# A change to a kernel

A Trainium2 kernel in Tile. Each change is traced through the code before it is run; then its result is given, and at the end why.

## The inputs

From the reference program:

~~~python
kernel_name = 'mk_gnn_resnorm_d1_gnn_128_55a191'
def setup_inputs(seed: int = 0):
    np.random.seed(seed)
    _w = jnp.asarray
    def _rec_inputs():
        import jax
        import jax.numpy as jnp
        _gk = jax.random.key(seed)
        x = -1.785e-05 + 0.08841 * jax.random.normal(jax.random.fold_in(_gk, 1), (50000, 128), jnp.float32)
        _s = jax.random.randint(jax.random.fold_in(_gk, 2), (400000,), 0, 50000, jnp.int32)
        _d = jax.random.randint(jax.random.fold_in(_gk, 3), (400000,), 0, 50000, jnp.int32)
        _loop = jnp.arange(50000, dtype=jnp.int32)
        src = jnp.concatenate([_s, _d, _loop])
        dst = jnp.concatenate([_d, _s, _loop])
        _o = jnp.argsort(dst, stable=True)
        src = src[_o]
        dst = dst[_o]
        edge_type_16 = jax.random.randint(jax.random.fold_in(_gk, 12), (850000,), 0, 16, jnp.int32)
        return x, src, dst, edge_type_16
    x, src, dst, edge_type_16 = _rec_inputs()
    def _L0_gnn_setup():
        import jax, jax.numpy as jnp
        import numpy as np
        N_ENT = 50000
        N_REL = 16
        N_BASES = 8
        H_DIM = 128
        N_EDGES = 800000
        def _rgcn_layer(h, src, dst, rel, basis, w_comp, loop_w, bias):
            W = jnp.einsum('rb,bio->rio', w_comp, basis)
            seg = dst.astype(jnp.int32) * N_REL + rel.astype(jnp.int32)
            agg = jax.ops.segment_sum(h[src], seg, num_segments=N_ENT * N_REL)
            agg = agg.reshape(N_ENT, N_REL, -1)
            msg = jnp.einsum('nri,rio->no', agg, W)
            out = msg + h @ loop_w + bias
            return jax.nn.relu(out)
        key = jax.random.key(seed)
        ks = jax.random.split(key, 12)
        s = 1.0 / np.sqrt(H_DIM)
        inp = {'entity_emb': jax.random.normal(ks[0], (N_ENT, H_DIM), jnp.float32) * s, 'basis1': jax.random.normal(ks[1], (N_BASES, H_DIM, H_DIM), jnp.float32) * s, 'w_comp1': jax.random.normal(ks[2], (N_REL, N_BASES), jnp.float32) * (1.0 / np.sqrt(N_BASES)), 'loop_w1': jax.random.normal(ks[3], (H_DIM, H_DIM), jnp.float32) * s, 'bias1': jnp.zeros((H_DIM,), jnp.float32), 'basis2': jax.random.normal(ks[4], (N_BASES, H_DIM, H_DIM), jnp.float32) * s, 'w_comp2': jax.random.normal(ks[5], (N_REL, N_BASES), jnp.float32) * (1.0 / np.sqrt(N_BASES)), 'loop_w2': jax.random.normal(ks[6], (H_DIM, H_DIM), jnp.float32) * s, 'bias2': jnp.zeros((H_DIM,), jnp.float32), 'src': jax.random.randint(ks[7], (N_EDGES,), 0, N_ENT, jnp.int32), 'dst': jax.random.randint(ks[8], (N_EDGES,), 0, N_ENT, jnp.int32), 'rel_type': jax.random.randint(ks[9], (N_EDGES,), 0, N_REL, jnp.int32)}
        return inp
    _L0_gnn_all = _L0_gnn_setup()
    _L0_gnn_in = {k: v for k, v in _L0_gnn_all.items() if k in ('basis1', 'w_comp1', 'loop_w1', 'bias1', 'basis2', 'w_comp2', 'loop_w2', 'bias2', )}
    del _L0_gnn_all
    return {
        "x": x,
        "src": src,
        "dst": dst,
        "edge_type_16": edge_type_16,
        "L0_gnn_basis1": _L0_gnn_in["basis1"],
        "L0_gnn_w_comp1": _L0_gnn_in["w_comp1"],
        "L0_gnn_loop_w1": _L0_gnn_in["loop_w1"],
        "L0_gnn_bias1": _L0_gnn_in["bias1"],
        "L0_gnn_basis2": _L0_gnn_in["basis2"],
        "L0_gnn_w_comp2": _L0_gnn_in["w_comp2"],
        "L0_gnn_loop_w2": _L0_gnn_in["loop_w2"],
        "L0_gnn_bias2": _L0_gnn_in["bias2"],
    }
~~~

## The kernel

This version passes the check below. Parts that the changes do not touch are left out, as marked.

~~~python
from contextlib import ExitStack
import concourse.bass as bass
import concourse.tile as tile
from concourse import mybir
from concourse._compat import with_exitstack
from concourse.bass import ds
F32 = mybir.dt.float32
I32 = mybir.dt.int32
BF16 = mybir.dt.bfloat16
U8 = mybir.dt.uint8
U16 = mybir.dt.uint16
AF = mybir.ActivationFunctionType
OP = mybir.AluOpType
AX = mybir.AxisListType
PSUM = bass.MemoryType.PSUM
DRAM = bass.MemoryType.DRAM
P = 128
EPR = 850000
ROW = 10
WN = 12
K = P // WN
S = K * WN
RUN = 672
HALF = K // 2
LIVE = HALF * P
BITS = 6
LK = 64
LBITS = 10
FETCH = 2
AT = 8
PER = 5
Q = AT // 2
BANK = 512
WEIGHTS = AT * PER * 8
BITS_AT_ONCE = BANK - WEIGHTS - WN
GATHERS = 5
J = 4
NEAR = 128
BATCH = 4
LAG = BATCH + 2
EPS = 1e-5
def divisor(n, most):
    return max(d for d in range(1, most + 1) if n % d == 0)
@with_exitstack
def tile_rgcn_resnorm(
    ctx: ExitStack,
    tc: tile.TileContext,
    x: bass.AP,
    edges: bass.AP,
    row_last: bass.AP,
    basis1: bass.AP,
# ... lines 52 to 59 left out
):
    nc = tc.nc
    N, D = x.shape
    NR, NB = w_comp1.shape
    E = edges.shape[1] // 3
    R, M = -(-E // RUN), E - N
    C = -(-M // (K * P))
    NG = -(-R // P)
    GN, NGR = J * P, -(-N // (J * P))
    T = P // NR // 2
    ROWS = list(range(0, 2 * C, P)) if 2 * C <= P else [0, *range(P - 8, 2 * C, P)]
    NP = NG * P * LIVE
    def needed(j):
        end = min(2 * C, ROWS[j + 1] if j + 1 < len(ROWS) else 2 * C) * LIVE
        return min(NG - 1, -(-(end + LIVE) * E // (M * RUN * P)) - 1) if j else 0
    assert D == P and N >= P and edges.shape[0] == 1 and AT * NR == P and PER * NB * WN <= BANK and AT * PER * NB == WEIGHTS and PER == HALF and S <= P and C >= 4 and M > 0 and N % C == 0 and N % J == 0 and J * D == BANK and C % BATCH == 1 and C > 4 * BATCH and RUN - LK // 2 == LIVE and 2 * C <= NG * P and N <= 1 << 16 and E % ROW == 0
    full, rest = divmod(N, P)
    U = divisor(full, 15)
    assert E < 1 << 24 and 2 * N < 1 << 24
    dram = ctx.enter_context(tc.tile_pool(name="dram", bufs=1, space=DRAM))
    H1 = dram.tile([N, D], F32, name="H1")
    FULL = dram.tile([2 * NP, 2], F32, name="FULL")
    REL = dram.tile([2 * C, LIVE], U8, name="REL")
    NL = -(-(N + LK) // GN) * GN
    LREL = dram.tile([2 * NL, 1], I32, name="LREL")
    consts = ctx.enter_context(tc.tile_pool(name="consts", bufs=1))
    ps_c = ctx.enter_context(tc.tile_pool(name="ps_c", bufs=1, space=PSUM))
    col = consts.tile([P, P], F32, name="col")
    nc.gpsimd.iota(col, pattern=[[1, P]], base=0, channel_multiplier=0, allow_small_or_imprecise_dtypes=True)
    part = consts.tile([P, 1], F32, name="part")
    nc.gpsimd.iota(part, pattern=[[0, 1]], base=0, channel_multiplier=1, allow_small_or_imprecise_dtypes=True)
    ident = consts.tile([P, P], F32, name="ident")
    nc.vector.tensor_scalar(ident, col, part, None, op0=OP.is_equal)
    fixed = ps_c.tile([P, BANK], F32, name="fixed")
    grid = fixed[:, WEIGHTS : WEIGHTS + WN]
    nc.vector.tensor_copy(grid, col[:, :WN])
    eps = consts.tile([P, 1], F32, name="eps")
    nc.vector.memset(eps, EPS)
    COMP, BASIS, LOOP, BIAS, EACH = [], [], [], [], []
    its_rel = consts.tile([P, 1], F32, name="its_rel")
    its_rel1 = consts.tile([P, 1], F32, name="its_rel1")
    def weighed():
        steps = consts.tile([P, AT - 1], F32, name="steps")
# ... lines 103 to 105 left out
        passed = consts.tile([P, AT - 1], F32, name="passed")
        nc.vector.tensor_scalar(passed, steps, part, None, op0=OP.is_le)
        its_tile = consts.tile([P, 1], F32, name="its_tile")
# ... lines 109 to 111 left out
        one_tile = consts.tile([P, AT], F32, name="one_tile")
# ... lines 113 to 115 left out
        ):
            bs = consts.tile([P, NB, D], F32, name=f"basis{n}")
            nc.scalar.dma_start(bs, basis.rearrange("b i o -> i b o"))
            BASIS.append(bs)
            wc = consts.tile([P, NR, NB], F32, name=f"comp{n}")
# ... lines 121 to 124 left out
            lw = consts.tile([P, D], F32, name=f"loop{n}")
            nc.scalar.dma_start(lw, loop_w)
            LOOP.append(lw)
            b = consts.tile([P, D], F32, name=f"bias{n}")
            nc.scalar.dma_start(b, bass.AP(tensor=bias.tensor, offset=bias.offset, ap=[[0, P], [1, D]]))
            BIAS.append(b)
            ec = consts.tile([P, NB], F32, name=f"ec{n}")
            nc.scalar.dma_start(
                ec, bass.AP(tensor=w_comp.tensor, offset=w_comp.offset, ap=[[0, AT], [NB, NR], [1, NB]])
            )
            each = consts.tile([P, AT, NB], F32, name=f"each{n}")
            nc.vector.tensor_tensor(
                each,
                ec[:, None, :].to_broadcast([P, AT, NB]),
                one_tile[:, :, None].to_broadcast([P, AT, NB]),
                op=OP.mult,
            )
            EACH.append(each)
    ps_a = ctx.enter_context(tc.tile_pool(name="ps_a", bufs=2, space=PSUM))
    ps_o = ctx.enter_context(tc.tile_pool(name="ps_o", bufs=3, space=PSUM))
    ps_n = ctx.enter_context(tc.tile_pool(name="ps_n", bufs=2, space=PSUM))
    def gather(to, of, idx):
        return nc.gpsimd.indirect_dma_start(
            out=to, out_offset=None, in_=of, in_offset=bass.IndirectOffsetOnAxis(ap=idx, axis=0)
        )
    def turned(h, m, sb):
        tp = ps_o.tile([P, BANK], F32, name="po")
        nc.tensor.transpose(tp[:, :m], h, ident[:m, :m])
        hT = sb.tile([P, P], F32, name="hT")
        nc.scalar.copy(hT[:, :m], tp[:, :m])
        return hT[:, :m]
    def column(j, first, ap):
        return bass.AP(tensor=edges.tensor, offset=edges.offset + j * E + first, ap=ap)
    rows = [consts.tile([P, K, D], F32, name=f"g{i}") for i in range(GATHERS)]
    src = consts.tile([P, 2 * C * HALF], I32, name="src")
    key = consts.tile([P, 2 * C * HALF], U8, name="key")
    node4 = consts.tile([P, C], F32, name="node4")
    which = consts.tile([P, C, J], U8, name="which")
    col4 = consts.tile([P, P], F32, name="col4")
    nc.gpsimd.iota(col4, pattern=[[J, P]], base=0, channel_multiplier=0, allow_small_or_imprecise_dtypes=True)
    first_of = consts.tile([1, C], F32, name="first_of")
    apart_by = consts.tile([P, 1], F32, name="apart_by")
    bad = consts.tile([1, 1], I32, name="bad")
    squares = consts.tile([P, NG], F32, name="squares")
    odd = consts.tile([P, 1], F32, name="odd")
    picked = consts.tile([P, 5 * NG + len(ROWS) + 2], F32, name="picked")
    ones = consts.tile([P, P], F32, name="ones")
    place = consts.tile([P, RUN], F32, name="place")
    bit = fixed[:, WEIGHTS + WN :].bitcast(I32)
    spread = [consts.tile([HALF, S], F32, name=f"spread{h}") for h in range(2)]
    within = consts.tile([P, 1], F32, name="within")
    odd_i = consts.tile([P, 1], I32, name="odd_i")
# ... lines 177 to 184 left out
    def set_up(pool):
        for h in range(2):
# ... lines 187 to 193 left out
            ahead = pool.tile([HALF, S], F32, name="ahead")
            nc.vector.tensor_scalar(ahead, spread[h], 0.0, None, op0=OP.is_ge)
            nc.vector.scalar_tensor_tensor(spread[h], spread[h], float(WN), ahead, op0=OP.is_lt, op1=OP.mult)
        later = pool.tile([HALF, 1], F32, name="later")
        nc.vector.tensor_scalar(later, part[:HALF], float(HALF), None, op0=OP.add)
        po = ps_o.tile([P, BANK], F32, name="po")
        nc.tensor.matmul(po[:S, :1], spread[0], part[:HALF], start=True, stop=False)
        nc.tensor.matmul(po[:S, :1], spread[1], later, start=False, stop=True)
        nc.vector.scalar_tensor_tensor(within[:S], po[:S, :1], float(-WN), part[:S], op0=OP.mult, op1=OP.add)
        yield
        none = pool.tile([P, NL // P], I32, name="none")
# ... lines 205 to 207 left out
        yield
    def read(j, to, first, step, length):
        whole = max(0, min(P, (E - length - first) // step + 1))
        at = j * E + first
        if whole:
            nc.sync.dma_start(
                to[:whole], bass.AP(tensor=edges.tensor, offset=edges.offset + at, ap=[[step, whole], [1, length]])
            )
        for row in range(whole, P):
            left = min(E - first - row * step, length)
            if left > 0:
                nc.sync.dma_start(
                    to[row : row + 1, :left],
                    bass.AP(tensor=edges.tensor, offset=edges.offset + at + row * step, ap=[[left, 1], [1, left]]),
                )
    def closed_up(word, low, last, bits, wanted=None):
        for b in range(bits):
            step = 1 << b
            end = last - step
            if wanted is not None:
                end = min(end, wanted + (1 << bits) - (2 << b))
            for a in range(0, end, BITS_AT_ONCE):
                k = min(BITS_AT_ONCE, end - a)
                nc.vector.tensor_scalar(
                    bit[:, :k], word[:, a + step : a + step + k], 1 << low + b, None, op0=OP.bitwise_and
# ... lines 233 to 235 left out
    def runs(g, pool, asked):
        r0 = g * P
        m = min(P, R - r0)
        word = pool.tile([P, RUN], I32, name="word")
        d_i = pool.tile([P, RUN + 1], I32, name="d_i")
        r_i = pool.tile([P, RUN], I32, name="r_i")
# ... lines 242 to 249 left out
        s_i = pool.tile([P, RUN], I32, name="s_i")
# ... lines 251 to 257 left out
        first = pool.tile([P, 1], F32, name="run_first")
        nc.vector.tensor_copy(first, d_i[:, 0:1])
        k_f = pool.tile([P, RUN], F32, name="k_f")
        nc.vector.tensor_scalar(k_f, d_i[:, :RUN], first, None, op0=OP.subtract)
        filled = nc.scalar.copy(quarters[:, :, 3], r_i)
        loop = pool.tile([P, RUN], F32, name="loop_f")
        nc.vector.tensor_tensor(loop, d_i[:, 1:], d_i[:, :RUN], op=OP.subtract)
        nc.vector.scalar_tensor_tensor(quarters[:, :, 2], loop, 0.0, k_f, op0=OP.is_equal, op1=OP.mult)
        loops = pool.tile([P, 1], F32, name="loops")
        nc.vector.tensor_tensor(loops, d_i[:, RUN:], d_i[:, 0:1], op=OP.subtract)
        taken = pool.tile([P, 1], F32, name="taken")
        if ends:
            nc.vector.tensor_scalar(taken, part, float(m - 1), float(RUN), op0=OP.is_lt, op1=OP.mult)
            some = pool.tile([P, 1], F32, name="some")
            nc.vector.tensor_scalar(
                some, part, float(m - 1), float(min(RUN, E - (r0 + m - 1) * RUN)), op0=OP.is_equal, op1=OP.mult
            )
            nc.vector.tensor_add(taken, taken, some)
            nc.vector.tensor_tensor(taken, taken, loops, op=OP.subtract)
        else:
            nc.vector.tensor_scalar(taken, loops, -1.0, float(RUN), op0=OP.mult, op1=OP.add)
        to = pool.tile([P, 1], F32, name="to")
        nc.vector.scalar_tensor_tensor(to, part, float(RUN), first, op0=OP.mult, op1=OP.subtract)
        nc.vector.tensor_scalar(to, to, float(r0 * RUN), 0.0, op0=OP.add, op1=OP.max)
        to_i = pool.tile([P, 1], I32, name="to_i")
        nc.vector.scalar_tensor_tensor(to_i, to, float(NP - LIVE), apart_by, op0=OP.min, op1=OP.add)
        full = pool.tile([P, LIVE, 2], F32, name="full")
        nc.vector.memset(full, 0.0)
# ... lines 286 to 291 left out
        real = pool.tile([P, LIVE], F32, name="real")
        nc.vector.tensor_scalar(real, place[:, :LIVE], taken, None, op0=OP.is_lt)
        nc.vector.tensor_tensor(full[:, :, 0], halves[:, :LIVE, 0], real, op=OP.mult)
        both = pool.tile([P, LIVE], F32, name="both")
# ... lines 296 to 325 left out
        before = [ROWS[j + 1] for j in range(len(ROWS) - 1) if needed(j) < g]
# ... lines 327 to 334 left out
    def loops_of(g, pool, m, d_i, k_f, r_i, loop, loops, asked):
        word = pool.tile([P, RUN], I32, name="l_word")
# ... lines 337 to 343 left out
        rel = pool.tile([P, LK], I32, name="l_rel")
# ... lines 345 to 347 left out
        to = pool.tile([P, 1], I32, name="l_to")
        nc.vector.scalar_tensor_tensor(to, odd, float(NL), d_i[:, 0:1], op0=OP.mult, op1=OP.add)
        yield
        nc.vector.tensor_scalar(picked[0:1, 5 * g + 4 : 5 * g + 5], d_i[0:1, 0:1], float(asked()), None, op0=OP.is_ge)
        nc.gpsimd.indirect_dma_start(
            out=LREL,
            out_offset=bass.IndirectOffsetOnAxis(ap=to[:m], axis=0),
            in_=rel[:m],
            in_offset=None,
        )
        yield
    def rows_of(j, pool):
        r0 = ROWS[j]
        m = (ROWS[j + 1] if j + 1 < len(ROWS) else 2 * C) - r0
        parts = [pool.tile([P, LIVE, 2], F32, name=name) for name in ("full", "parts")]
        for h in range(2):
# ... lines 364 to 369 left out
        srcf = pool.tile([P, LIVE], F32, name="both")
        nc.vector.tensor_tensor(srcf[:m], parts[0][:m, :, 0], parts[1][:m, :, 0], op=OP.add)
        node = pool.tile([P, RUN], I32, name="word")[:, :LIVE]
# ... lines 373 to 375 left out
        def put(of, to):
            at = to[:, r0 * HALF : (r0 + m) * HALF].rearrange("e (r k) -> e k r", k=HALF)
            for k0 in range(0, HALF, BANK // P):
                n = min(BANK // P, HALF - k0)
                tp = ps_a.tile([P, BANK], F32, name="pa")
                for k in range(n):
                    nc.tensor.transpose(
                        tp[:, k * P : k * P + m], of[:m, (k0 + k) * P : (k0 + k + 1) * P], ident[:m, :m]
                    )
                t = tp[:, : n * P].rearrange("e (k r) -> e k r", r=P)[:, :, :m]
                if to is src:
                    placed = nc.vector.tensor_scalar(at[:, k0 : k0 + n, :], t, float(N - 1), None, op0=OP.min)
                else:
                    placed = nc.scalar.copy(at[:, k0 : k0 + n, :], t)
            return placed
        placed = put(srcf, src)
        begin = pool.tile([P, HALF], F32, name="begin")
        tiles = halves[:m, :, 0].rearrange("p (k e) -> p k e", e=P)
        nc.vector.tensor_copy(begin[:m], tiles[:, :, 0])
        keyf = pool.tile([P, RUN], I32, name="l_word").bitcast(F32)[:, :LIVE]
        nc.vector.tensor_tensor(
            keyf[:m].rearrange("p (k e) -> p k e", e=P),
            tiles,
            begin[:m, :, None].to_broadcast([m, HALF, P]),
            op=OP.subtract,
        )
        if (r0 + m) * LIVE > M:
            last = pool.tile([P, 1], F32, name="last")
# ... lines 404 to 406 left out
            beyond = pool.tile([P, LIVE], F32, name="real")
# ... lines 408 to 411 left out
        rel8 = pool.tile([P, LIVE], U8, name="rel8")
# ... lines 413 to 417 left out
        po = ps_o.tile([P, BANK], F32, name="po")
        nc.tensor.transpose(po[:HALF, :m], begin[:m], ident[:m, :m])
        offs = pool.tile([HALF, P], F32, name="offs")
        nc.scalar.copy(offs[:, :m], po[:HALF, :m])
        c0, cs = r0 // 2, m // 2
        half = offs[:, :m].rearrange("k (c h) -> k c h", h=2)
        nc.vector.tensor_copy(first_of[:, c0 : c0 + cs], half[0:1, :, 0])
        yield
        po = ps_o.tile([P, BANK], F32, name="po")
        for h in range(2):
            nc.tensor.matmul(po[:S, :cs], spread[h], half[:, :, h], start=h == 0, stop=h == 1)
        at_i = pool.tile([P, P // 2], I32, name="at_i")
        nc.vector.tensor_scalar(at_i[:S, :cs], po[:S, :cs], within[:S], None, op0=OP.add)
        j_i = pool.tile([P, P // 2], I32, name="j_i")
        nc.vector.tensor_scalar(j_i[:S, :cs], at_i[:S, :cs], J - 1, None, op0=OP.bitwise_and)
# ... lines 433 to 451 left out
    def count_up(pool):
        last = 5 * NG + len(ROWS)
        off = pool.tile([1, C], F32, name="off_all")
        even = pool.tile([1, C], F32, name="even")
# ... lines 456 to 473 left out
        pick = pool.tile([P, 2], F32, name="pick")
        nc.vector.tensor_reduce(pick[:, 0:1], squares, AX.X, OP.add)
        nc.vector.tensor_reduce(pick[:, 1:2], picked, AX.X, OP.add)
        total = ps_o.tile([P, BANK], F32, name="po")
        nc.tensor.matmul(total[:1, :2], ones[:, 0:1], pick, start=True, stop=True)
        off = pool.tile([1, 2], F32, name="off2")
# ... lines 480 to 484 left out
    def normed(t, k, m, to, sb):
        st = sb.tile([P, k, 6], F32, name="st")
        mv = sb.tile([P, k, 2], F32, name="mv")
        for j in range(k):
            nc.vector.bn_stats(st[:m, j, :], t[:, j, :])
            nc.vector.bn_aggr(mv[:m, j, :], st[:m, j, :])
        sd = sb.tile([P, k], F32, name="sd")
        nc.scalar.activation(sd[:m], mv[:m, :, 1], AF.Sqrt, bias=eps[:m])
        yield
        rs = sb.tile([P, k], F32, name="rs")
        nc.vector.reciprocal(rs[:m], sd[:m])
        nm = sb.tile([P, k], F32, name="nm")
        nc.vector.scalar_tensor_tensor(nm[:m], mv[:m, :, 0], -1.0, rs[:m], op0=OP.mult, op1=OP.mult)
        yield
        for j in range(k):
            nc.scalar.activation(to[:, j, :], t[:, j, :], AF.Identity, bias=nm[:m, j : j + 1], scale=rs[:m, j : j + 1])
    def chunked():
        with (
            tc.tile_pool(name="pr", bufs=1) as pr,
            tc.tile_pool(name="hp", bufs=2) as hp,
            tc.tile_pool(name="sb", bufs=3) as sb,
        ):
            def ks(c):
                return min(K, -(-M // P) - c * K)
            ALONE = C - BATCH - 1
            def nodes(g):
                return min(GN, N - g * GN) // J
            def first(g):
                return max(0, -(-(g * GN - NEAR) // (N // C)) - 1)
            def final(g):
                return min(C - 1, ((g + 1) * GN - 1 + NEAR) // (N // C))
            def of_group(of, g):
                return of[g * GN : g * GN + nodes(g) * J, :].rearrange("(p j) d -> p j d", j=J)
            def weights(c, n):
                m = min(AT, 2 * (C - c)) * NR
                rel = hp.tile([P, LIVE], U8, name="rel")
                nc.sync.dma_start(
                    rel[:m],
                    bass.AP(
                        tensor=REL.tensor, offset=REL.offset + 2 * c * LIVE, ap=[[LIVE, m // NR], [0, NR], [1, LIVE]]
                    ),
                )
                is_rel = hp.tile([P, LIVE], F32, name="is_rel", bufs=1)
                nc.vector.tensor_scalar(is_rel[:m], rel[:m], its_rel[:m], None, op0=OP.is_equal)
                yield
                pm = fixed[:, :WEIGHTS]
                of = pm.rearrange("e (t j) -> e t j", t=AT)
                for j in range(PER):
                    nc.tensor.matmul(
                        of[:, :, j * NB : (j + 1) * NB],
                        is_rel[:m, j * P : (j + 1) * P],
                        EACH[n][:m],
                        start=True,
                        stop=True,
                    )
                yield pm.rearrange("e (t b) -> e t b", b=NB)
            def loop_weights(g, n):
                few = min(T, NGR - g)
                m = few * NR
                rel = hp.tile([P // 2, 2, GN], I32, name="lrel", bufs=1)
                for h in range(2):
                    nc.sync.dma_start(
                        rel[:m, h, :],
                        bass.AP(
                            tensor=LREL.tensor,
                            offset=LREL.offset + h * NL + g * GN,
                            ap=[[GN, few], [0, NR], [1, GN]],
                        ),
                    )
                yield
                is_rel = rel.bitcast(F32)
                for h in range(2):
                    nc.vector.tensor_scalar(is_rel[:m, h, :], rel[:m, h, :], its_rel1[:m], None, op0=OP.is_equal)
                    if h == 0:
                        yield
                po = ps_o.tile([P, BANK], F32, name="po")
                of = po[:, : J * T * NB].rearrange("p (j t) -> p j t", j=J)
                for j in range(J):
                    for h in range(2):
                        nc.tensor.matmul(
                            of[:, j, :],
                            is_rel[:m, h, :].rearrange("k (p j) -> k p j", j=J)[:, :, j],
                            EACH[n][:m, :T, :].rearrange("k t b -> k (t b)"),
                            start=h == 0,
                            stop=h == 1,
                        )
                lw = hp.tile([P, J, T, NB], F32, name="lw")
                nc.scalar.copy(lw, of.rearrange("p j (t b) -> p j t b", b=NB))
                yield lw
            def from_itself(g, of, n):
                m = nodes(g)
                h = sb.tile([P, J, D], F32, name="h_own", bufs=1)
                nc.sync.dma_start(h[:m], of_group(of, g))
                if g % T == 0:
                    for some in loop_weights(g, n):
                        lws[:] = [some]
                        yield
                else:
                    yield
                lw = lws[0]
                po = ps_o.tile([P, BANK], F32, name="po")
                for j in range(J):
                    nc.tensor.transpose(po[:, j * P : j * P + m], h[:m, j, :], ident[:m, :m])
                    if j % 2:
                        yield
                hT = sb.tile([P, J, P], F32, name="hT", bufs=2)
                nc.scalar.copy(hT[:, :, :m], po.rearrange("p (j e) -> p j e", j=J)[:, :, :m])
                hTs[g] = hT
                yield
                ls = sb.tile([P, J, D], F32, name="ls")
                lss[g] = ls
                few = BANK // D
                if g == 0:
                    nc.vector.tensor_copy(by[:, NB, :], BIAS[n])
                for j in range(J):
                    for b in range(0, NB, few):
                        hb = ps_o.tile([P, BANK], F32, name="po")
# ... lines 602 to 618 left out
            def slots(c, k, aT, n):
                for _ in range(NB):
                    yield
                ps = ps_o.tile([P, BANK], F32, name="po")
                for b in range(NB):
                    nc.tensor.matmul(
                        ps[: k * WN, :D], aT[:, b, : k * WN], BASIS[n][:, b, :], start=b == 0, stop=b == NB - 1
                    )
                yield spread_out(c, ps[:, :D])
            def spread_out(c, of):
                k = ks(c) * WN
                st = sb.tile([P, J, D], F32, name="slots", bufs=BATCH)
                nc.vector.tensor_tensor(
                    st[:k],
                    of[:k, None, :].to_broadcast([k, J, D]),
                    which[:k, c, :, None].to_broadcast([k, J, D]),
                    op=OP.mult,
                )
                return st
            def slots_of_batch(c, aT, st, n):
                for _ in range(2):
                    yield
                ps = ps_o.tile([P, BANK], F32, name="po")
                for b in range(NB):
                    nc.tensor.matmul(
                        ps[:, : BATCH * S], BASIS[n][:, b, :], aT[:, b, :], start=b == 0, stop=b == NB - 1
                    )
                by_slot = sb.tile([P, BATCH * S], F32, name="by_slot", bufs=1)
                nc.scalar.copy(by_slot, ps[:, : BATCH * S])
                for _ in range(NB - 2):
                    yield
                po = ps_o.tile([P, BANK], F32, name="po")
                for q in range(BATCH):
                    nc.tensor.transpose(po[:S, q * P : (q + 1) * P], by_slot[:, q * S : (q + 1) * S], ident)
                    if q == 1:
                        yield
                for q in range(BATCH):
                    st[c + q] = spread_out(c + q, po[:, q * P : (q + 1) * P])
                    if q == 1:
                        yield
                yield
            def masks_of(c):
                k, masks = ks(c) * WN, []
                for g in range(NGR):
                    if first(g) <= c <= final(g):
                        own = sb.tile([P, P], F32, name=f"own{g % 2}", bufs=2)
                        nc.vector.tensor_scalar(
                            own[:k], col4[:k], node4[:k, c : c + 1], float(-g * GN), op0=OP.subtract, op1=OP.is_equal
                        )
                        masks.append((g, own[:k]))
                return masks
            def to_nodes(c, n):
                k, ended = ks(c) * WN, []
                of = st.pop(c)
                for g, own in masks.pop(c):
                    m = nodes(g)
                    if c == first(g):
                        sums[g] = ps_n.tile([P, BANK], F32, name="pn")
                        if n:
                            xw = xws[g] = sb.tile([P, J, D], F32, name="xw", bufs=2)
                            nc.sync.dma_start(xw[:m], of_group(x, g))
                    nc.tensor.matmul(
                        sums[g],
                        own,
                        of[:k].rearrange("s j d -> s (j d)"),
                        start=c == first(g),
                        stop=c == final(g),
# ... lines 686 to 695 left out
            def finish(g, n):
# ... lines 697 to 699 left out
                if n == 0:
                    yield
                    nc.scalar.activation(ls, ls, AF.Relu)
                    nc.sync.dma_start(of_group(H1, g), ls)
                else:
                    nc.vector.scalar_tensor_tensor(ls, ls, 0.0, xws.pop(g)[:m], op0=OP.max, op1=OP.add)
                    yield
# ... lines 707 to 709 left out
            def done(steps):
                for _ in steps:
                    pass
# ... lines 713 to 722 left out
            beginning = ExitStack()
            beginning.enter_context(tc.issue_after(placed.ins))
            with tc.issue_after(filled.ins):
                weighed()
# ... lines 727 to 743 left out
            ordered = ExitStack()
            ordered.enter_context(tc.manual_schedule(engines={mybir.EngineType.PE, mybir.EngineType.Pool, mybir.EngineType.DVE, mybir.EngineType.Activation}))
            for n, of in enumerate((x, H1)):
                aTs, st, hots, masks, sums, lss, xws, hTs, lws, ending = {}, {}, {}, {}, {}, {}, {}, {}, [], []
                by = hp.tile([P, NB + 1, D], F32, name="by", bufs=1)
                def hot_of(c, pm):
                    own = hp.tile([P, K, WN], BF16, name="own")
                    nc.vector.tensor_tensor(
                        own[:, : ks(c)],
                        grid[:, None, :].to_broadcast([P, ks(c), WN]),
                        key[:, c * K : c * K + ks(c), None].to_broadcast([P, ks(c), WN]),
                        op=OP.is_equal,
                    )
                    hot = hp.tile([P, K, NB, WN], F32, name="hot", bufs=3)
                    nc.vector.tensor_tensor(
                        hot[:, : ks(c)],
                        pm[:, c % Q * K : c % Q * K + ks(c), :, None].to_broadcast([P, ks(c), NB, WN]),
                        own[:, : ks(c), None, :].to_broadcast([P, ks(c), NB, WN]),
                        op=OP.mult,
                    )
                    return hot
                def sum_up(c):
                    at = c % BATCH * S
                    for st[c] in slots(c, ks(c), aTs[c // BATCH][:, :, at : at + S], n):
                        yield
                def added_in(c):
                    if c < ALONE + 2:
                        return [c - LAG] if c >= LAG else []
                    at = ALONE - BATCH + 2 * (c - ALONE - 2)
                    return [at, at + 1] if c < C else list(range(at, C))
                def own_of_all():
                    for g in range(NGR):
                        while now[0] < min(first(g) + LAG - 5, C - LAG - 2):
                            yield
                        if n == 0 and g % T == 0:
                            end = min(N, (g + T) * GN)
                            while stored[0] < min(NG, -(-(end + NEAR) * E // (N * RUN * P))):
                                next(coming)
                            loaded[0] = end
                        yield from from_itself(g, of, n)
                        made[0] = g + 1
                def add(c):
                    for g in to_nodes(c, n):
                        assert made[0] > g
                        ending.append(finish(g, n))
                def beside(t, c, owning, summing):
                    if t in (0, 5, 7):
                        next(owning, None)
                    if c < ALONE + 2:
                        if t in (1, 3, 6, 9):
                            next(summing, None)
                    elif 1 <= t <= 4:
                        for _ in range(NB // 4):
                            next(summing, None)
                        if t == 4:
                            done(summing)
                            if c == C - 1:
                                done(sum_up(c - 1))
                    if t in (2, 6, 9) and ending:
                        if next(ending[0], 0) == 0:
                            ending.pop(0)
                    if t == 8:
                        for one in added_in(c):
                            add(one)
                weigh = weights(0, n)
                next(weigh)
                now, made = [0], [0]
                owning = own_of_all()
                for c in range(C):
                    now[0] = c
                    if n == 0 and c:
                        next(coming, None)
                        while ready[0] + 1 < len(ROWS) and 2 * min(C, c + FETCH + 5) > ROWS[ready[0] + 1]:
                            next(coming)
                    for to in range(0 if c == 0 else c + FETCH, min(C, c + FETCH + 1)):
                        buffer = (n * C + to) % GATHERS
                        for k in range(ks(to)):
                            gather(rows[buffer][:, k, :], of, src[:, to * K + k : to * K + k + 1])
                    g = rows[(n * C + c) % GATHERS]
                    if c == 0:
                        pm = next(weigh)
                        hots[0] = hot_of(0, pm)
                        hots[1] = hot_of(1, pm)
                        if n == 0:
                            done(first_runs)
                    hot = hots.pop(c)
                    if c % BATCH == 0:
                        aTs[c // BATCH] = hp.tile([P, NB, BATCH * S], F32, name="aT")
                    aT, place_of = aTs[c // BATCH], c % BATCH * S
                    if c >= ALONE + 2:
                        if c == ALONE + 2:
                            done(summing)
                        summing = sum_up(c - 2)
                    elif c % BATCH == 0:
                        summing = slots_of_batch(c - BATCH, aTs[c // BATCH - 1], st, n) if c else iter(())
                    for k in range(0, K, PER):
                        m = min(PER, ks(c) - k)
                        if m > 0:
                            pa = ps_a.tile([P, BANK], F32, name="pa")
                        for i in range(PER):
                            if i < m:
                                nc.tensor.matmul(
                                    pa[:, i * NB * WN : (i + 1) * NB * WN],
                                    g[:, k + i, :],
                                    hot[:, k + i].rearrange("e b w -> e (b w)"),
                                    start=True,
                                    stop=True,
                                )
                            if i == m - 1:
                                nc.scalar.copy(
                                    aT[:, :, place_of + k * WN : place_of + (k + m) * WN].rearrange(
                                        "d b (i w) -> d i b w", w=WN
                                    ),
                                    pa[:, : m * NB * WN].rearrange("d (i b w) -> d i b w", i=m, w=WN),
                                )
                            beside(k + i, c, owning, summing)
                    if c + 2 < C:
                        if (c + 2) % Q == 0:
                            pm = next(weigh)
                        hots[c + 2] = hot_of(c + 2, pm)
                        if c + 3 < C and (c + 3) % Q == 0:
                            weigh = weights(c + 3, n)
                            next(weigh)
                    for one in added_in(c + 1) if c + 1 < C else ():
                        masks[one] = masks_of(one)
                    if n == 0 and c == 3:
# ... lines 870 to 882 left out
    def summed():
        L1 = dram.tile([N, D], F32, name="L1")
        L2 = dram.tile([N, D], F32, name="L2")
        with tc.tile_pool(name="io", bufs=2) as io, tc.tile_pool(name="sbf", bufs=2) as sb:
            before = io.tile([P, P], F32, name="before", bufs=1)
            nc.vector.tensor_scalar(before, col, part, None, op0=OP.is_lt)
            def components(rl, p, n):
                hot = sb.tile([P, ROW, NR], F32, name="hot")
# ... lines 891 to 896 left out
                each = sb.tile([P, ROW, NB, NR], F32, name="each", bufs=1)
# ... lines 898 to 903 left out
                comp = sb.tile([P, ROW, NB], F32, name="comp")
                nc.vector.tensor_reduce(comp[:p], each[:p], AX.X, OP.add)
                return comp[:p]
            def load(of, n0, k, m, name):
                t = io.tile([P, U, D], F32, name=name)
                nc.sync.dma_start(t[:m, :k, :], of[ds(n0, k * m), :].rearrange("(j p) d -> p j d", p=m))
                return t
            def looped(h, n, L, m, n0):
                op = ps_n.tile([P, BANK], F32, name="pn")[:, :D]
                nc.tensor.matmul(op[:m], turned(h, m, sb), LOOP[n], start=True, stop=True)
                s = sb.tile([P, D], F32, name="sl")
                nc.vector.tensor_add(s[:m], op[:m], BIAS[n][:m])
                nc.sync.dma_start(L[ds(n0, m), :], s[:m])
            def hidden_looped(s, xt, m, n0):
                t = sb.tile([P, D], F32, name="tf")
                nc.scalar.activation(t[:m], s, AF.Relu)
                nc.sync.dma_start(H1[ds(n0, m), :], t[:m])
                looped(t[:m], 1, L2, m, n0)
            def norm(s, xt, m, n0):
                t = sb.tile([P, D], F32, name="tf")
                nc.vector.scalar_tensor_tensor(t[:m], s, 0.0, xt, op0=OP.max, op1=OP.add)
                for _ in normed(t[:m, None, :], 1, m, t[:m, None, :], sb):
                    pass
                nc.sync.dma_start(out[ds(n0, m), :], t[:m])
            def nodes(of, then, also=None):
                def body(n0, k, m):
                    ht = load(of, n0, k, m, "ht")
                    xt = load(also, n0, k, m, "xf") if also is not None else None
                    for j in range(k):
                        then(ht[:m, j, :], xt[:m, j, :] if xt is not None else None, m, n0 + j * m)
                with tc.For_i(0, full // U, 1) as i:
                    body(i * (U * P), U, P)
                if rest:
                    body(full * P, 1, rest)
            def added(h, n, L):
                def block(r0, p):
                    raw = io.tile([P, 3, ROW], I32, name="raw_f")
# ... lines 941 to 945 left out
                    sr = io.tile([P, ROW], I32, name="sr_f")
                    nc.vector.tensor_copy(sr[:p], raw[:p, 0, :])
                    to = io.tile([P, ROW], I32, name="to_f")
                    nc.vector.tensor_copy(to[:p], raw[:p, 1, :])
                    tf = io.tile([P, ROW], F32, name="tf_f")
                    nc.vector.tensor_copy(tf[:p], raw[:p, 1, :])
                    comp = components(raw[:p, 2, :], p, n)
                    for e in range(ROW):
                        g = sb.tile([P, D], F32, name="g_f")
                        gather(g[:p], h, sr[:p, e : e + 1])
                        gT = turned(g[:p], p, sb)
                        msg = sb.tile([P, D], F32, name="msg")
                        for b in range(NB):
                            if b % (BANK // D) == 0:
                                mb = ps_a.tile([P, BANK], F32, name="pa")
                                nc.tensor.matmul(
                                    mb[:p, :BANK],
                                    gT,
                                    BASIS[n][:, b : b + BANK // D, :].rearrange("p b d -> p (b d)"),
                                    start=True,
                                    stop=True,
                                )
                            of = mb[:p, b % (BANK // D) * D : (b % (BANK // D) + 1) * D]
                            by = comp[:, e, b : b + 1]
                            if b == 0:
                                nc.vector.tensor_scalar(msg[:p], of, by, None, op0=OP.mult)
                            else:
                                nc.vector.scalar_tensor_tensor(msg[:p], of, by, msg[:p], op0=OP.mult, op1=OP.add)
                        at = tf[:p, e : e + 1]
                        tp = ps_o.tile([P, BANK], F32, name="po")
                        nc.tensor.transpose(tp[:p, :p], at.to_broadcast([p, p]), ident[:p, :p])
                        same = sb.tile([P, P], F32, name="same")
                        nc.vector.tensor_scalar(same[:p, :p], tp[:p, :p], at, None, op0=OP.is_equal)
                        scr = sb.tile([P, P], F32, name="scr_f")
                        nb = sb.tile([P, 1], F32, name="nb")
# ... lines 981 to 983 left out
                        late = sb.tile([P, 1], F32, name="late")
                        nc.vector.tensor_scalar(late[:p], nb[:p], 0.0, float(N), op0=OP.is_gt, op1=OP.mult)
                        write = sb.tile([P, 1], I32, name="write")
                        nc.vector.tensor_add(write[:p], late[:p], at)
                        op = ps_n.tile([P, BANK], F32, name="pn")[:, :D]
                        nc.tensor.matmul(op[:p], same[:p, :p], msg[:p], start=True, stop=True)
                        old = sb.tile([P, D], F32, name="old")
                        gather(old[:p], L, to[:p, e : e + 1])
                        new = sb.tile([P, D], F32, name="new")
                        nc.vector.tensor_add(new[:p], op[:p], old[:p])
# ... lines 994 to 1014 left out
_BASIS = ["basis1", "w_comp1", "loop_w1", "bias1", "basis2", "w_comp2", "loop_w2", "bias2"]
def build(arrays):
    import concourse.bacc as _bacc
    nc = _bacc.Bacc("TRN2", target_bir_lowering=False, num_devices=1)
    args = [
        nc.dram_tensor(name, a.shape, mybir.dt.from_np(a.dtype), kind="ExternalInput").ap()
        for name, a in arrays.items()
    ]
    args.append(nc.dram_tensor("out_0_dram", arrays["in_x_dram"].shape, F32, kind="ExternalOutput").ap())
    with tile.TileContext(nc) as tc:
        tile_rgcn_resnorm(tc, *args)
    return nc
def laid_out(inputs):
    import numpy as np
    src, dst, rel = (np.asarray(inputs[k]).reshape(-1, EPR) for k in ("src", "dst", "edge_type_16"))
    arrays = {
        "x": np.asarray(inputs["x"]),
        "edges": np.concatenate([src, dst, rel], axis=1),
        "row_last": dst[:, -1],
    } | {k: np.asarray(inputs[f"L0_gnn_{k}"]) for k in _BASIS}
    return {f"in_{k}_dram": np.ascontiguousarray(a) for k, a in arrays.items()}
def kernel(**inputs):
    from concourse.bass_utils import run_bass_kernel_spmd as _run
    arrays = laid_out(inputs)
    nc = build(arrays)
    r = _run(nc, [arrays], core_ids=[0])
    return r.results[0]["out_0_dram"]
~~~

## The check

Each version is built for the chip and then run in the instruction-level simulator with its race detector on. The run must end, and the outputs must be finite and agree with the reference within bounds. A version can fail by a data race, a semaphore race, a deadlock, NaN or inf, wrong values, a read of memory that it has not written, or a refusal by the build. The simulator fills memory that was never written with NaN and refuses most reads of bytes that still belong to an earlier tile. Tile gives a tile its slot at its first write; tiles of one tag take their slots in the order in which the code first writes them, while other ready work may be reordered; a deadlock over slots is found when the kernel is built.

## Change 1, to the kernel above

~~~diff
--- before.py
+++ after.py
@@ -37,7 +37,7 @@
 J = 4
 NEAR = 128
 BATCH = 4
-LAG = BATCH + 2
+LAG = BATCH + 3
 EPS = 1e-5
 def divisor(n, most):
     return max(d for d in range(1, most + 1) if n % d == 0)
@@ -141,7 +141,8 @@
             )
             EACH.append(each)
     ps_a = ctx.enter_context(tc.tile_pool(name="ps_a", bufs=2, space=PSUM))
-    ps_o = ctx.enter_context(tc.tile_pool(name="ps_o", bufs=3, space=PSUM))
+    ps_o = ctx.enter_context(tc.tile_pool(name="ps_o", bufs=2, space=PSUM))
+    ps_b = ctx.enter_context(tc.tile_pool(name="ps_b", bufs=1, space=PSUM))
     ps_n = ctx.enter_context(tc.tile_pool(name="ps_n", bufs=2, space=PSUM))
     def gather(to, of, idx):
         return nc.gpsimd.indirect_dma_start(
@@ -568,6 +569,8 @@
                             start=h == 0,
                             stop=h == 1,
                         )
+                    if j + 1 < J:
+                        yield
                 lw = hp.tile([P, J, T, NB], F32, name="lw")
                 nc.scalar.copy(lw, of.rearrange("p j (t b) -> p j t b", b=NB))
                 yield lw
@@ -577,7 +580,8 @@
                 nc.sync.dma_start(h[:m], of_group(of, g))
                 if g % T == 0:
                     for some in loop_weights(g, n):
-                        lws[:] = [some]
+                        if some is not None:
+                            lws[:] = [some]
                         yield
                 else:
                     yield
@@ -638,15 +642,17 @@
             def slots_of_batch(c, aT, st, n):
                 for _ in range(2):
                     yield
-                ps = ps_o.tile([P, BANK], F32, name="po")
+                ps = ps_b.tile([P, BANK], F32, name="pb")
                 for b in range(NB):
+                    if b:
+                        yield
                     nc.tensor.matmul(
                         ps[:, : BATCH * S], BASIS[n][:, b, :], aT[:, b, :], start=b == 0, stop=b == NB - 1
                     )
                 by_slot = sb.tile([P, BATCH * S], F32, name="by_slot", bufs=1)
                 nc.scalar.copy(by_slot, ps[:, : BATCH * S])
-                for _ in range(NB - 2):
-                    yield
+                yield
+                yield
                 po = ps_o.tile([P, BANK], F32, name="po")
                 for q in range(BATCH):
                     nc.tensor.transpose(po[:S, q * P : (q + 1) * P], by_slot[:, q * S : (q + 1) * S], ident)
@@ -769,7 +775,7 @@
                 def added_in(c):
                     if c < ALONE + 2:
                         return [c - LAG] if c >= LAG else []
-                    at = ALONE - BATCH + 2 * (c - ALONE - 2)
+                    at = ALONE + 2 - LAG + 2 * (c - ALONE - 2)
                     return [at, at + 1] if c < C else list(range(at, C))
                 def own_of_all():
                     for g in range(NGR):
~~~

### Trace

**Step 1. The hunks.**
- `LAG` goes from 6 to 7. It enters `added_in`, the bounds in `own_of_all` and the assembly of `masks`.
- PSUM: `ps_o` (tag `po`) goes from 3 slots to 2, and a new `ps_b` (tag `pb`) has 1.
- `loop_weights` gains three bare yields between the `j` groups of matmuls.
- `from_itself` keeps `lws` unless `some is not None`.
- `slots_of_batch` accumulates in `pb` with a yield before each `b` from 1 to 7, and then has two yields in place of six.
- `added_in` has a tail base of `ALONE + 2 - LAG`.

**Step 2. Constants and PSUM.**
- M = 800000, K = 10, S = 120, so C = ceil(800000/1280) = 625 and ALONE = 620. N//C = 80, GN = 512, NGR = 98 and T = 4.
- Banks: 1 (`ps_c`) + 2 (`ps_a`) + 2 + 1 + 2 = 8. PSUM has 8 banks, so the build has room.

**Step 3. Does the split accumulation in `pb` stay whole?** The eight matmuls use `start=b == 0`, and other PE work now runs between them. The Trainium skill's PSUM page says that a first matmul clears the written bits of its own bank only. `pb` is the pool's only tag and has a single slot, so no other group shares its bank. `ps[:, : BATCH * S]` is 480 fp32, or 1920 bytes, which fits one bank. `by_slot` is copied by ScalarE after b = 7. This closes.

**Step 4. The split `loop_weights`.** Each `j` group's pair of matmuls is finished before its yield, so no accumulation is left open in the bank. The first bare yields deliver `None`, which the new guard ignores. In between, `po` stays held in one of two slots, and the other serves the remaining users in turn. `lws[0]` is read only after the loop ends. This closes.

**Step 5. When is `st` ready in the steady state?** `summing` gets four calls a chunk, at t = 1, 3, 6, 9, starting at chunk 4m.
- Calls 1 and 2 pass the first two yields. Calls 3 to 9 issue b = 0..6.
- Call 10 issues b = 7 and the copy, and call 11 is bare.
- Call 12 makes `po` and two transposes. Call 13 makes the other two and spreads chunks 4m-4 and 4m-3. Call 14 spreads 4m-2 and 4m-1.

Calls 13 and 14 fall at t = 1 and t = 3 of chunk 4m+3. `added_in(4m+3)` is [4m-4] at t = 8, so `st.pop` finds its tile. `aT` of the batch is last read at chunk 4m+2, before its slot returns at 4m+4.

Tag `slots` has `bufs=BATCH` = 4. The next batch writes at chunk 4m+7, t = 1 and 3. The previous occupants were read at 4m+3 to 4m+6, t = 8. The steady state is sound.

**Step 6. Is `from_itself` early enough for `assert made[0] > g`?** Group g starts at first(g)+2 and is needed at first(g)+7, t = 8. The calls at t = 0, 5, 7 give 18. A group with g % 4 == 0 now uses 6 yields for weights, 2 for transposes, 1 after `hT`, and then those in the partly left out `hb` loops. Call those H. It needs 10 + H calls, so H up to 8 passes the assert. The loops have J * (NB/few) = 4 * 2 = 8 bodies. H itself is in left-out lines. No assertion failure is shown.

**Step 7. The tail, by hand.**
- `added_in(619..621)` gives 612, 613, 614.
- `added_in(622)`: at = 620 + 2 - 7 = 615, giving [615, 616].
- 623 gives [617, 618], 624 gives [619, 620], and 625 gives 621..624.

Nothing is skipped or doubled. Before the change, 622 gave [616, 617], and 615 had already been added at 621.

**Step 8. The slots of `st` at chunk 622.** Batch 616..619 begins at chunk 620 and gets eight calls by the end of 621. At the head of chunk 622, `if c == ALONE + 2: done(summing)` runs the rest, including all four spreads. With four slots, 616, 617, 618 and 619 take those of 612, 613, 614 and 615.

The first three were read by t = 8 of chunks 619 to 621. But 615 is read by `to_nodes(615)` only at t = 8 of chunk 622, later in PE's order. VectorE therefore stops at spread 619 until PE reaches that matmul. `manual_schedule` names PE and DVE, so both keep the code's order. Before the change spread 619 had no such wait.

**Step 9. Can PE reach t = 8 with VectorE stopped?**
- Its `hot` for 622 was written at the end of 620, and the masks for 615 at the end of 621. `pa` is emptied by ScalarE, so the chunk's own matmuls proceed.
- The `po` slots remain. The transposed tile of batch 616..619 is still to be read by spread 619, so it holds one of the two.
- At t = 4 `done(summing)` runs `sum_up(620)`, whose `ps` is also a `po`. Its reader, spread 620, is behind spread 619 on VectorE, so it holds the second slot if it gets one.
- Any third `po` request on PE before t = 8 then cannot be served. Its slot waits for VectorE, VectorE waits for `to_nodes(615)`, and that is behind the request on PE. A `po` taken at t = 0 and emptied by VectorE would block `sum_up(620)` in the same way.

**Step 10. Does `owning` request a `po` in chunk 622?** Group 96 has first(96) = ceil(49024/80) - 1 = 612, so it starts at 614. Numbering the calls from 614, it ends at call 10 + H, and group 97 (bound C - LAG - 2 = 616) begins in that same call. Group 97 needs 1 + 2 + 1 yields before its `hb` tiles.

With one yield per `hb` body, H = 8. Group 96 ends at call 18 (619, t = 7), and the `hb` bodies of group 97 fall on calls 22 to 29. Chunk 622 holds calls 25 to 27, at t = 0, 5, 7, and each requests `hb = ps_o.tile(...)`. That closes the cycle.

With H of 4 the group would be finished by call 22 and PE would get through. The yields are left out, so this is likely rather than certain.

**Step 11. Would the old timing have met this?** Under the same H, group 96 started at 613 and needed 15 calls, to 617 t = 7. Group 97 ended at 621, t = 7. Chunk 622 had no `hb`, spread 619 had a free slot, and `po` had three slots. Only spread 620 waited for chunk 616, with nothing between it and t = 8 that asked for a `po`. The later lag brings the requests into chunk 622; the longer weights and the smaller pool tighten it further.

**Step 12. Remaining places.** `own0`/`own1` have two slots each. At 621 the masks of 615 (groups 95, 96) and 616 (group 96) fit. The final list now has four entries, where it had three. How the tail after the loop makes their masks is left out and not judged. `ls`, `hT` and `h_own` keep their relative timing.

**Step 13. Weighing.** Values, accumulation and banks hold. The fault that stands is the circular wait at chunk 622: spread 619 needs the slot of chunk 615, whose reader on PE is behind requests for a `po` that VectorE must release. It rests on the spacing of the `hb` bodies. The forecast is a deadlock over slots, found while building.

Verdict before the run: it deadlocks (chance of passing: 25 in 100).

### Result

The version deadlocked.

~~~text
DeadlockException: Deadlock detected!
Tile xw_47134 (needed by I-47135, InstDMACopy from kernel.py::685) is waiting for a slot of tag 'xw' (without tag= or offset=, a tile's tag is its name) of pool 'sb' (bufs=2); all of that tag's slots are held by xw_46363, xw_46647.
Tile lrel_47627 (needed by I-47628, InstDMACopy from kernel.py::547) is waiting for a slot of tag 'lrel' (without tag= or offset=, a tile's tag is its name) of pool 'hp' (bufs=1); all of that tag's slots are held by lrel_46016.
Tile h_own_46359 (needed by I-46360, InstDMACopy from kernel.py::580) is waiting for a slot of tag 'h_own' (without tag= or offset=, a tile's tag is its name) of pool 'sb' (bufs=1); all of that tag's slots are held by h_own_46014.
Tile rel_46224 (needed by I-46225, InstDMACopy from kernel.py::522) is waiting for a slot of tag 'rel' (without tag= or offset=, a tile's tag is its name) of pool 'hp' (bufs=2); all of that tag's slots are held by rel_45804, rel_45978.
Tile po_45621 (needed by I-45622, InstMatmult from kernel.py::628) is waiting for a slot of tag 'po' (without tag= or offset=, a tile's tag is its name) of pool 'ps_o' (bufs=2); all of that tag's slots are held by po_45597, po_45612.
Tile slots_45608 (needed by I-45609, InstTensorTensor from kernel.py::635) is waiting for a slot of tag 'slots' (without tag= or offset=, a tile's tag is its name) of pool 'sb' (bufs=4); all of that tag's slots are held by slots_45391, slots_45602, slots_45604, slots_45606.
If the tiles on a line above must be live at the same time, raise bufs= for their tag or give some of them another tag.
  line 1045, in kernel: nc = build(arrays)
  line 1030, in build: with tile.TileContext(nc) as tc:
~~~

## Trying a fix

Steps 8 and 9 found it: slots_45608 is spread 619, blocked by chunk 615's slots_45391. po_45597, the transposed batch, and po_45612, likely `hb`, block po_45621 of `sum_up(620)`. Chunk 615 must be added by 621; `sum_up` needs `pb`, because spread 620 could repeat the cycle.

~~~diff
--- before.py
+++ after.py
@@ -624,5 +624,5 @@
                 for _ in range(NB):
                     yield
-                ps = ps_o.tile([P, BANK], F32, name="po")
+                ps = ps_b.tile([P, BANK], F32, name="pb")
                 for b in range(NB):
                     nc.tensor.matmul(
@@ -774,7 +774,7 @@
                         yield
                 def added_in(c):
-                    if c < ALONE + 2:
+                    if c < ALONE + 1:
                         return [c - LAG] if c >= LAG else []
-                    at = ALONE + 2 - LAG + 2 * (c - ALONE - 2)
+                    at = ALONE + 1 - LAG + 2 * (c - ALONE - 1)
                     return [at, at + 1] if c < C else list(range(at, C))
                 def own_of_all():
~~~

Chunk 621 adds 614 and 615, so all four spreads of the last batch have slots. With `sum_up(620)` in `pb`, the requests at t = 5 and 7 can use both `po` slots before `to_nodes(616)`. No memory is added. Chunk 621 fills both slots of `own0` and `own1`. Group 97 gets its first chunk, 619, at 623, t = 8; with H at most 8 it ends at t = 7. The left-out tail remains the main risk. Chance of passing: 77 in 100.

The patched version passed the check.

The run confirms that the two hunks together let the build order the program and that its outputs pass; the patched version was not run on a chip. Neither hunk was run alone. The patch cures the fault. It gives up the later additions of 615, 617, 619 and 621, and two `sum_up` accumulations can no longer be held at once. More `slots` buffers are another place to mend. That po_45612 is an `hb` tile is a guess at left-out lines.

## Why change 1 failed

`manual_schedule` names PE and DVE and keeps them in code order, and a slot is freed only when all of its tile's accessors are done. A write whose slot is freed by a later instruction on PE therefore stops VectorE, and PE must reach that instruction without a slot that VectorE has still to release. Before the change `added_in(621)` was [615], so every spread of the last full batch found a free slot, and `po` had three slots.

On a chip. The build stops while the instructions are being ordered, so no program exists and nothing reaches a chip.

On a chip. The build stops while the instructions are being ordered, so no program exists and nothing reaches a chip.

The trace in hindsight. The forecast was right. Steps 8 and 9 decided it and hold: the blocked request is `sum_up(620)` itself, the case that step 9 gives as a `po` "taken at t = 0 and emptied by VectorE". Step 10 rested on left-out yields (H = 8); the result settles that a second `po` was held there, though not that it is an `hb`. The last sentence of step 12 is inexact: for a group with `g % T == 0` the three added yields of `loop_weights` put the transposes, `hT` and `ls` three calls further behind the load of `h_own`. The patched version passed with that spacing. The patched version does not settle the end-of-loop masks that step 12 left unjudged with four entries, since it has [622, 623, 624] there, three as before the change.

To carry over. When a change delays the reader of a ring of tiles under a fixed engine order, recount live tiles against `bufs` in the drain at the end of the loop as well as in the steady state. Then list every other slot request that stands between the blocked write and the reader that would free it.
